# A change to a kernel

A Trainium2 kernel in raw Bass. Each change is traced through the code before it is run; then its result is given, and at the end why.

## The inputs

The reference program's inputs, by name, type and shape:

~~~text
x: float32 [128, 64, 128]
adj: int32 [128, 64, 64]
L0_gnn_W: float32 [128, 128]
L0_gnn_a_src: float32 [128]
L0_gnn_a_dst: float32 [128]
L0_ffn_Wr: float32 [128, 8]
L0_ffn_br: float32 [8]
L0_ffn_ln_g: float32 [8, 128]
L0_ffn_ln_b: float32 [8, 128]
L0_ffn_W1: float32 [8, 128, 512]
L0_ffn_b1: float32 [8, 512]
L0_ffn_W2: float32 [8, 512, 128]
L0_ffn_b2: float32 [8, 128]
L1_gnn_W: float32 [128, 128]
L1_gnn_a: float32 [256, 1]
L1_ffn_gate_w: float32 [128, 8]
L1_ffn_gate_b: float32 [8]
L1_ffn_W1: float32 [8, 128, 256]
L1_ffn_b1: float32 [8, 256]
L1_ffn_W2: float32 [8, 256, 128]
L1_ffn_b2: float32 [8, 128]
~~~

## The kernel

This version passes the check below. Parts that the changes do not touch are left out, as marked.

~~~python
from contextlib import ExitStack
import concourse.bass as bass
from concourse import mybir
ALU = mybir.AluOpType
ACT = mybir.ActivationFunctionType
AX_X = mybir.AxisListType.X
F32 = mybir.dt.float32
F16 = mybir.dt.float16
BF16 = mybir.dt.bfloat16
I32 = mybir.dt.int32
U32 = mybir.dt.uint32
P = 128
D = 128
NODES = 64
N_TOK = 128 * NODES
TILES = 8
BLK = TILES * P
NBLK = N_TOK // BLK
NE = 8
TOP = 2
GRP = 256
GT = GRP // P
NG = 72
CAP = N_TOK + GRP
SPARE = NG * GRP - N_TOK * TOP
ROWS = NE * CAP + SPARE
ROW_W = D + 2
NO_TOKEN = 4 * N_TOK
AHEAD = 4
SPAN = 2 * AHEAD
TURNS = NG // SPAN - 1
EPS = 1e-5
S_X, S_W, S_H = 1024.0, 64.0, 32.0
HID = [512, 256]
MASKED = [-1.0e9, -9.0e15]
BIG = 3.0e38
C_ID, C_TRI, C_REV, C_TOK, C_BASE, C_G, C_END = 0, 128, 256, 320, 328, 336, 336 + NG
class Chain:
    def __init__(self, eng, sem):
        self.eng, self.sem, self.base, self.k = eng, sem, 0, 0
    def did(self, ins):
        ins.then_inc(self.sem, 1)
        self.k += 1
    def wait(self):
        self.eng.wait_ge(self.sem, self.base + self.k)
    def loop(self, i, first, per):
        self.start = self.base + self.k
        self.base, self.k = self.start + (i - first) * per, 0
    def looped(self, turns, per):
        assert self.k == per, ("signals of a turn", self.k)
        self.base, self.k = self.start + turns * per, 0
def wait_past(eng, sem, value):
    if not (isinstance(value, int) and value <= 0):
        eng.wait_ge(sem, value)
class LayerSems:
    def __init__(self, sem, sems, L):
        self.x_in, self.taken, self.x_done = sems(f"x_in{L}"), sem(f"taken{L}"), sem(f"x_done{L}")
        self.st1, self.st2 = sem(f"st1_{L}"), sem(f"st2_{L}")
        self.xn_ready, self.xT_ps, self.xT_sb = sem(f"xn_ready{L}"), sem(f"xT_ps{L}"), sem(f"xT_sb{L}")
        self.e_ps, self.e_copied, self.e_ready = sem(f"e_ps{L}"), sem(f"e_copied{L}"), sem(f"e_ready{L}")
        self.hs_ps, self.hs_sb = sem(f"hs_ps{L}"), sem(f"hs_sb{L}")
        self.E_sb, self.ET_ps, self.ET_sb = sem(f"E_sb{L}"), sem(f"ET_ps{L}"), sem(f"ET_sb{L}")
        self.att_ps, self.att_sb = sem(f"att_ps{L}"), sem(f"att_sb{L}")
        self.xt_ready, self.xtT_ps, self.xtT_sb = sem(f"xt_ready{L}"), sem(f"xtT_ps{L}"), sem(f"xtT_sb{L}")
        self.lg_done, self.lg_copied, self.hot_ready = sem(f"lg_done{L}"), sem(f"lg_copied{L}"), sem(f"hot_ready{L}")
        self.rexp, self.rank_done = sem(f"rexp{L}"), sem(f"rank_done{L}")
        self.ff_ready, self.hi_ready = sem(f"ff_ready{L}"), sem(f"hi_ready{L}")
        self.slots_ready, self.x1w_ready = sem(f"slots_ready{L}"), sem(f"x1w_ready{L}")
        self.scattered, self.stored = sems(f"scattered{L}"), sems(f"stored{L}")
        self.tables, self.pads_out = sem(f"tables{L}"), sem(f"pads_out{L}")
        self.g_loaded, self.y_out = sems(f"g_loaded{L}_", AHEAD), sems(f"y_out{L}_", AHEAD)
        self.gT_ps, self.gT_sb = sem(f"gT_ps{L}"), sem(f"gT_sb{L}")
        self.h_ps, self.act_done, self.h_split = sem(f"h_ps{L}"), sem(f"act_done{L}"), sem(f"h_split{L}")
        self.y_done, self.y_ready, self.placed = sem(f"y_done{L}"), sem(f"y_ready{L}"), sem(f"placed{L}")
def block_at(i, d):
    return 2 * i + d, d % 2, i + d // 2
DVE_SIGNALS = [108, 112]
def gnn_moe_kernel(nc, x, adj, gW0, a_src, a_dst, Wr0, br0, ln_g, ln_b, W1_0, b1_0, W2_0, b2_0,
                   gW1, a_1, Wr1, br1, W1_1, b1_1, W2_1, b2_1, consts, out):
    NC = [h // P for h in HID]
    row_buf = [nc.dram_tensor(f"row_buf{L}", [ROWS, ROW_W], F32, kind="Internal").ap() for L in range(2)]
    x1_buf = [nc.dram_tensor(f"x1_buf{L}", [N_TOK, ROW_W], F32, kind="Internal").ap() for L in range(2)]
    y_buf = [nc.dram_tensor(f"y_buf{L}", [TOP * N_TOK, D], F32, kind="Internal").ap() for L in range(2)]
    Wr, br, b2 = [Wr0, Wr1], [br0, br1], [b2_0, b2_1]
    W1, W2 = [W1_0, W1_1], [W2_0, W2_1]
    with ExitStack() as ctx:
        def sb(name, shape, dt=F32):
            return ctx.enter_context(nc.sbuf_tensor(name, shape, dt))
        def sem(name):
            return ctx.enter_context(nc.semaphore(name))
        def sems(name, n=2):
            return [sem(f"{name}{k}") for k in range(n)]
        cst = sb("cst", [P, C_END])
        ident = cst[:, C_ID:C_ID + P]
# ... lines 95 to 118 left out
        half_bits = sb("half_bits", [P, 2 * TILES], I32)
        rstd1, nmr1 = sb("rstd1", [P, 2 * TILES]), sb("nmr1", [P, 2 * TILES])
        rstd2, nmr2 = sb("rstd2", [P, TILES]), sb("nmr2", [P, TILES])
        xn = sb("xn", [P, TILES, D])
        xnT = sb("xnT", [P, TILES, P])
        xt = sb("xt", [P, TILES, D])
        xtT = sb("xtT", [P, TILES, P])
        keep = sb("keep", [P, TILES * NODES])
        e_sb = sb("e_sb", [P, TILES * NODES])
        e_act = sb("e_act", [P, TILES * NODES])
        e_msk = sb("e_msk", [P, TILES * NODES])
        e_max = sb("e_max", [P, TILES])
        e_dif = sb("e_dif", [P, TILES * NODES])
        pair_e = sb("pair_e", [P, TILES, P])
        pair_eT = sb("pair_eT", [P, TILES, P])
        h_sb = sb("h_sb", [P, TILES, D])
        sum_sb, rinv = sb("sum_sb", [P, TILES]), sb("rinv", [P, TILES])
        h_new = sb("h_new", [P, TILES, D])
        lg_raw = sb("lg_raw", [P, TILES, NE])
        x1w = [sb(f"x1w{q}", [P, TILES, ROW_W]) for q in range(2)]
        xff = sb("xff", [P, TILES, D])
        pay = [sb(f"pay{q}", [P, TILES, ROW_W]) for q in range(2)]
        slot = [sb(f"slot{q}", [P, TOP, TILES], U32) for q in range(2)]
        tok_run = sb("tok_run", [P, TILES])
        base_run = [sb(f"base_run{L}", [P, NE]) for L in range(2)]
        lg, eq1, ca, lg2, eq2, cb = (sb(n, [P, TILES, NE]) for n in ("lg", "eq1", "ca", "lg2", "eq2", "cb"))
        l_max, r1, l_max2, r2 = (sb(n, [P, TILES]) for n in ("l_max", "r1", "l_max2", "r2"))
        hot = sb("hot", [P, TOP, TILES, NE])
        hot_any = sb("hot_any", [P, TILES, NE], BF16)
        rx = sb("rx", [P, TILES, NE + 1])
        rex = sb("rex", [P, TILES, NE + 1])
        den = sb("den", [P, TILES])
        pos = sb("pos", [P, TILES, NE])
        hot_pos = sb("hot_pos", [P, TOP, TILES, NE])
        slot_f = sb("slot_f", [P, TOP, TILES])
        pad_row = sb("pad_row", [P, ROW_W])
        fin_x = [t[:, :, :] for t in (*xin, *x1w, *pay)]
        fin_y = [[yin[q][:, k, :, :] for k in range(TOP)] for q in range(2)] + \
                [[h_sb[:, :, :], h_new[:, :, :]], [pair_e[:, :, :], pair_eT[:, :, :]]]
        cnt, ng_e, one8, cum = (sb(n, [P, NE]) for n in ("cnt", "ng_e", "one8", "cum"))
        cnt_i, end_i = sb("cnt_i", [P, NE], I32), sb("end_i", [P, NE], I32)
        past = sb("past", [P, NG, NE])
        past_n = sb("past_n", [P, NG, NE])
        grp_e, grp_b, grp_c, grp_r = (sb(n, [P, NG]) for n in ("grp_e", "grp_b", "grp_c", "grp_r"))
        grp_ei, grp_ri = sb("grp_ei", [P, NG], I32), sb("grp_ri", [P, NG], I32)
        g_in = [sb(f"g_in{k}", [P, GT, ROW_W]) for k in range(AHEAD)]
        g_xT = [sb(f"g_xT{q}", [P, 2, GRP], F16) for q in range(2)]
        g_act = [t[:, :, :].rearrange("p t d -> p (t d)").rearrange("p (c r) -> p c r", c=4) for t in (xn, xt)]
        g_h = [t[:, :, :].rearrange("p t d -> p (t d)").bitcast(F16).rearrange("p (h c r) -> p h c r", h=2, c=4)
               for t in (xnT, xtT)] + [sb(f"g_h{k}", [P, 2, 4, GRP], F16)[:, :, :, :] for k in (2, 3)]
        g_y = [sb(f"g_y{k}", [P, GT, D]) for k in range(AHEAD)]
        g_k = sb("g_k", [P, GT])
        g_row = [sb(f"g_row{k}", [P, GT]) for k in range(AHEAD)]
        g_dst = [sb(f"g_dst{k}", [P, GT], U32) for k in range(AHEAD)]
        bank = [ctx.enter_context(nc.psum_tensor(f"bank{k}", [P, 512], F32)) for k in range(8)]
        lg_ps = bank[7][:, 0:TILES * NE]
        rank_ps = bank[7][:, 64:64 + TILES * NE]
        tot_ps = bank[7][:, 128:128 + NE]
        cst_in, vec_in, gw_in, rt_in = sem("cst_in"), sem("vec_in"), sem("gw_in"), sem("rt_in")
        stage_in, stage_used = sem("stage_in"), sem("stage_used")
        set_ready, vecT_ps, vec_ready, set_ps, set_sb, ttl_ps = (
            sem("set_ready"), sem("vecT_ps"), sem("vec_ready"), sem("set_ps"), sem("set_sb"), sem("ttl_ps"))
        dve_chain = sem("dve_chain")
        bw_ps, pool_turns = sem("bw_ps"), sem("pool_turns")
        spare_out = sem("spare_out")
        w_ready = sems("w_ready")
        fin_in, fin_done, out_st = sems("fin_in", NBLK), sem("fin_done"), sems("out_st", NBLK)
        SL = []
        for L in range(2):
            s = LayerSems(sem, sems, L)
            SL.append(s)
        block = ctx.enter_context(nc.Block())
        def table_values(eng, table, g, n, top):
            at = table[0:1, g:g + n] if isinstance(g, int) else table[0:1, bass.ds(g, n)]
            return nc.values_load_multi_w_load_instructions(at, engines=[eng], min_val=0, max_val=top,
                skip_runtime_bounds_check_because="the table's values are clamped to this range when it is made")[1]
        per = 2
# ... lines 196 to 198 left out
        def _(sp):
            sp.dma_start(cst[:, :], consts).then_inc(cst_in, 16)
            rows = [(b1_0.rearrange("e (c p) -> (e c) p", p=P), V_B1[0]), (b1_1.rearrange("e (c p) -> (e c) p", p=P), V_B1[1]),
                    (ln_g, V_G), (ln_b, V_B), (a_src.unsqueeze(0), V_A), (a_dst.unsqueeze(0), V_A + 1),
                    (a_1.rearrange("(k p) o -> k (p o)", p=P), V_A + 2)]
            for src, at in rows:
                sp.dma_start(vec_rows[at:at + src.shape[0], :], src).then_inc(vec_in, 16)
            sp.dma_start(gw[0][:, :], gW0).then_inc(gw_in, 16)
            sp.dma_start(gw[1][:, :], gW1).then_inc(gw_in, 16)
            tok3 = lambda ap, n: ap[bass.ds(n * BLK, BLK), :].rearrange("(t p) w -> p t w", p=P)
            def load_early(L, n, q):
                sp.dma_start(adj_in[q][:, :, :], tok3(adj, n)).then_inc(SL[L].x_in[q], 16)
                load_results(L, n, q)
            def load_results(L, n, q):
                s = SL[L]
                if L == 1:
                    for k in range(TOP):
                        sp.dma_start(yin[q][:, k, :, :], y_buf[0][bass.ds(n * BLK + k * N_TOK, BLK), :].rearrange(
                            "(t p) w -> p t w", p=P)).then_inc(s.x_in[q], 16)
            def load_x(L, n, q):
                if L == 0:
                    sp.dma_start(xin[q][:, :, 0:D], tok3(x, n)).then_inc(SL[L].x_in[q], 16)
                else:
                    sp.dma_start(xin[q][:, :, :], tok3(x1_buf[0], n)).then_inc(SL[L].x_in[q], 16)
            def store(L, n, q):
                sp.wait_ge(SL[L].x1w_ready, n + 1)
                sp.dma_start(tok3(x1_buf[L], n), x1w[q][:, :, :]).then_inc(SL[L].stored[q], 16)
            stages = [(out_v[0], NE * HID[0]), (hid_v[0], NE * HID[0]), (out_v[1], NE * HID[1]), (hid_v[1], NE * HID[1])]
            def load_stage(m):
                if m:
                    sp.wait_ge(stage_used, m)
                src, width = stages[m]
                sp.dma_start(w_stage[:, 0:width].rearrange("p (a b) -> p a b", a=src.shape[1]), src).then_inc(stage_in, 16)
            def blocks(L):
# ... lines 233 to 245 left out
                def step(i, d):
                    n, q, turn = block_at(i, d)
                    if isinstance(n, int) and n < 0 or not isinstance(n, int) or n + 3 < NBLK:
                        sp.wait_ge(s.taken, n + 2)
                        load_early(L, n + 3, (q + 1) % 2)
                    if not isinstance(n, int) or 0 <= n < NBLK - 2:
                        sp.wait_ge(s.x_done, n + 1)
                        load_x(L, n + 2, q)
                    if not isinstance(n, int) or n >= 1:
                        store(L, n - 1, (q + 1) % 2)
# ... lines 256 to 280 left out
                def load_group(g, k):
                    r = sp.value_load(grp_ri[0:1, bass.ds(g, 1)], min_val=0, max_val=ROWS - GRP)
                    sp.dma_start(g_in[k][:, :, :], row_buf[L][bass.ds(r, GRP), :].rearrange("(t p) w -> p t w", p=P)
                                 ).then_inc(s.g_loaded[k], 16)
# ... lines 285 to 292 left out
            def all_written(L):
                for k in range(AHEAD):
                    sp.wait_ge(SL[L].y_out[k], 16 * GT * NG // AHEAD)
            def all_stored(L):
                for q in range(2):
                    sp.wait_ge(SL[L].stored[q], 16 * NBLK // 2)
# ... lines 299 to 309 left out
            def last_x(n):
                sp.dma_start(fin_x[n % len(fin_x)], tok3(x1_buf[1], n)).then_inc(fin_in[n], 16)
            def last_results(n):
                for k in range(TOP):
                    sp.dma_start(fin_y[n % len(fin_y)][k], y_buf[1][n * BLK + k * N_TOK:(n + 1) * BLK + k * N_TOK, :].rearrange(
                        "(t p) w -> p t w", p=P)).then_inc(fin_in[n], 16)
# ... lines 316 to 331 left out
        def _(pool):
            for L in range(2):
                s = SL[L]
                with pool.Fori(0, NBLK // per) as i:
                    for q in range(2):
                        pool.wait_ge(s.slots_ready, per * i + q + 1)
                        pool.sem_inc(pool_turns, 1)
                        for k in range(TOP):
                            for t in range(TILES):
                                pool.indirect_dma_start(
                                    row_buf[L][:, :], bass.IndirectOffsetOnAxis(ap=slot[q][:, k, t:t + 1], axis=0),
                                    pay[q][:, t, :], None).then_inc(s.scattered[q], 16)
                with pool.Fori(0, NG // AHEAD) as i:
                    for k in range(AHEAD):
                        pool.wait_ge(s.y_ready, AHEAD * i + k + 1)
                        pool.sem_inc(pool_turns, 1)
                        for t in range(GT):
                            pool.indirect_dma_start(
                                y_buf[L][:, :], bass.IndirectOffsetOnAxis(ap=g_dst[k][:, t:t + 1], axis=0),
                                g_y[k][:, t, :], None, bounds_check=TOP * N_TOK - 1, oob_is_err=False
                            ).then_inc(s.y_out[k], 16)
        @block.tensor
        def _(pe):
            pe.wait_ge(vec_in, 16 * 7)
            pe.wait_ge(cst_in, 16)
            nc.tensor.transpose(bank[0][:, 0:68], vec_rows[:, :], ident[0:68, 0:68]).then_inc(vecT_ps, 1)
            pe.wait_ge(gw_in, 32)
            for L in range(2):
                last = nc.tensor.transpose(bank[1][:, L * P:(L + 1) * P], gw[L][:, :], ident)
            last.then_inc(set_ps, 1)
            pe.wait_ge(vec_ready, 1)
            for k in range(4):
                lhsT = gw[0] if k < 2 else gwT[1]
                last = nc.tensor.matmul(bank[2][:, k * NODES:(k + 1) * NODES], lhsT[:, :], att_vec[:, k, :],
                                        start=True, stop=True)
            last.then_inc(ttl_ps, 1)
            pe.wait_ge(set_sb, 1)
            pe.wait_ge(rt_in, 16 * 6)
            def transpose_tiles(src, done):
                for t in range(TILES):
                    last = nc.tensor.transpose(bank[t // 4][:, (t % 4) * P:(t % 4 + 1) * P], src[:, t, :], ident)
                    if t % 4 == 3:
                        last.then_inc(done, 1)
            def transpose_input(L, n):
                pe.wait_ge(SL[L].xn_ready, n + 1)
                transpose_tiles(xn, SL[L].xT_ps)
            def features(L, n):
                s = SL[L]
                w_h = gwT[0] if L == 0 else gw[1]
                pe.wait_ge(s.xT_sb, 2 * n + 2)
                halves = xnT[:, :, :].rearrange("p t (g j) -> p t g j", g=2)
                for g in range(2):
                    nc.tensor.matmul(bank[2][g * NODES:(g + 1) * NODES, :], to_score[:, 2 * L + 1, :], halves[:, :, g, :],
                                     start=True, stop=False, skip_group_check=True)
                for t in range(TILES):
                    last = nc.tensor.matmul(bank[2][:, t * NODES:(t + 1) * NODES], xnT[:, t, :], to_score[:, 2 * L, :],
                                            start=False, stop=(t == TILES - 1), skip_group_check=True)
                last.then_inc(s.e_ps, 1)
                for t in range(TILES):
                    last = nc.tensor.matmul(bank[3 + t // 4][:, (t % 4) * P:(t % 4 + 1) * P], xnT[:, t, :], w_h[:, :],
                                            start=True, stop=True)
                last.then_inc(s.hs_ps, 1)
            def transpose_exps(L, n):
                pe.wait_ge(SL[L].E_sb, n + 1)
                transpose_tiles(pair_e, SL[L].ET_ps)
            def attention(L, n):
                s = SL[L]
                pe.wait_ge(s.hs_sb, n + 1)
                for t in range(TILES):
                    if t % 4 == 0:
                        pe.wait_ge(s.ET_sb, 2 * n + 1 + t // 4)
                    last = nc.tensor.matmul(bank[5 + t // 4][:, (t % 4) * P:(t % 4 + 1) * P], pair_eT[:, t, :], h_sb[:, t, :],
                                            start=True, stop=True)
                last.then_inc(s.att_ps, 1)
            def ranks(L, n):
                s = SL[L]
                pe.wait_ge(s.hot_ready, n + 1)
                hot_v = hot_any[:, :, :].rearrange("p t e -> p (t e)")
                nc.tensor.matmul(rank_ps, tri16[:, :], hot_v, start=True, stop=False, skip_group_check=True)
                for d in range(1, TILES):
                    nc.tensor.matmul(rank_ps[:, d * NE:], ones16[:, :], hot_v[:, 0:(TILES - d) * NE],
                                     start=False, stop=(d == TILES - 1), skip_group_check=True)
                for t in range(TILES):
                    last = nc.tensor.matmul(tot_ps, ones16[:, :], hot_v[:, t * NE:(t + 1) * NE],
                                            start=(t == 0), stop=(t == TILES - 1), skip_group_check=True)
                last.then_inc(s.rank_done, 1)
            def transpose_x1(L, n):
                pe.wait_ge(SL[L].xt_ready, n + 1)
                transpose_tiles(xt, SL[L].xtT_ps)
            def logits(L, n):
                s = SL[L]
                pe.wait_ge(s.xtT_sb, 2 * n + 2)
                for t in range(TILES):
                    last = nc.tensor.matmul(lg_ps[:, t * NE:(t + 1) * NE], xtT[:, t, :], wr[L][:, :], start=True, stop=True)
                last.then_inc(s.lg_done, 1)
            def blocks(L):
                def step(n, first=False, last=False):
                    if not first:
                        logits(L, n - 1)
                    transpose_exps(L, n)
                    attention(L, n)
                    if not last:
                        transpose_input(L, n + 1)
                    if not first:
                        ranks(L, n - 1)
                    if not last:
                        features(L, n + 1)
                    transpose_x1(L, n)
                transpose_input(L, 0)
                features(L, 0)
                step(0, first=True)
                with pe.Fori(0, NBLK // per - 1) as i:
                    for d in (1, 2):
                        step(per * i + d)
                step(NBLK - 1, last=True)
                logits(L, NBLK - 1)
                ranks(L, NBLK - 1)
            def groups(L):
                s = SL[L]
                x_ps = [bank[b][:, 0:GRP].bitcast(F16).rearrange("p (h n) -> p h n", h=2) for b in (4, 7)]
                def to_feature_rows(k, turn):
                    q, turn = k % 2, SPAN // AHEAD * turn + k // AHEAD
                    pe.wait_ge(s.g_loaded[k % AHEAD], 16 * (turn + 1))
                    rows16 = g_in[k % AHEAD][:, :, :].bitcast(F16)
                    for hl in range(2):
                        for t in range(GT):
                            last = nc.tensor.transpose(x_ps[q][:, hl, t * P:(t + 1) * P],
                                                       rows16[:, t, hl * D:(hl + 1) * D], ident16[:, :])
                    last.then_inc(s.gT_ps, 1)
                def experts(g, n):
                    return table_values(mybir.EngineType.PE, grp_ei, g, n, NE - 1)
                def up(g, q, e):
                    wait_past(pe, s.act_done, (g - 1) * NC[L])
                    pe.wait_ge(s.gT_sb, g + 1)
                    w = w1[L][:, :, :, :].rearrange("p e a h -> p (e a h)")
                    for c in range(NC[L]):
                        dst = bank[2 * q + c // 2][:, (c % 2) * GRP:(c % 2 + 1) * GRP]
                        for m, (wp, xp) in enumerate(((0, 0), (0, 1), (1, 0))):
                            last = nc.tensor.matmul(dst, w[:, bass.ds(e * (2 * HID[L]) + (wp * HID[L] + c * P), P)],
                                                    g_xT[q][:, xp, :], start=(m == 0), stop=(m == 2))
                        if c % 2:
                            last.then_inc(s.h_ps, 1)
                def down(g, k, e):
                    w = w2[L][:, :, :, :, :].rearrange("p e c a d -> p (e c a d)")
                    wait_past(pe, s.y_ready, g - 1)
                    hid = g_h[k % AHEAD]
                    pe.wait_ge(s.h_split, (NC[L] // 2) * (g + 1))
                    for t in range(GT):
                        m = 0
# ... lines 481 to 487 left out
                    last.then_inc(s.y_done, 1)
                pe.wait_ge(s.tables, 1)
                pe.wait_ge(w_ready[L], 1)
                for k in range(2):
                    to_feature_rows(k, 0)
# ... lines 493 to 496 left out
                def turn(i, last=False):
                    es = experts(SPAN * i, SPAN if last else SPAN + 2)
                    for k in range(SPAN):
                        g = SPAN * i + k
                        if not last or k + 3 < SPAN:
                            to_feature_rows(k + 3, i)
                        if not last or k + 2 < SPAN:
                            up(g + 2, k % 2, es[k + 2])
                        down(g, k, es[k])
                turn(0)
                with pe.Fori(1, TURNS) as i:
                    turn(i)
                turn(TURNS, last=True)
            for L in range(2):
                blocks(L)
                if L == 0:
                    pe.wait_ge(stage_in, 32)
                    for e in range(NE):
                        for c in range(NC[0]):
                            k = e * NC[0] + c
                            last = nc.tensor.matmul(bank[0][:, k:k + 1], w_stage[:, e * HID[0] + c * P:e * HID[0] + (c + 1) * P],
                                                    vec_cols[:, V_B + e:V_B + e + 1], start=True, stop=True)
                    last.then_inc(bw_ps, 1)
                groups(L)
        @block.scalar
        def _(act):
            act.wait_ge(set_sb, 1)
            def copy_bank(b, dst, k, func=ACT.Copy):
                return nc.scalar.activation(dst[:, 4 * k:4 * k + 4, :], bank[b + k][:, :].rearrange("p (t d) -> p t d", d=P), func)
            def copy_transposed(n, ps, dst, copied):
                for k in range(2):
                    act.wait_ge(ps, 2 * n + 1 + k)
                    copy_bank(0, dst, k).then_inc(copied, 1)
            def normalise(dst, src, rstd, nmr, at):
                for t in range(TILES):
                    last = nc.scalar.activation(dst[:, t, :], src[:, t, :], ACT.Identity, bias=nmr[:, at + t:at + t + 1],
                                                scale=rstd[:, at + t:at + t + 1])
                return last
            def norm_input(L, n, q):
                act.wait_ge(SL[L].st1, n + 1)
                normalise(xn, xin[q][:, :, 0:D], rstd1, nmr1, 0).then_inc(SL[L].xn_ready, 1)
            def copy_logits(L, n):
                act.wait_ge(SL[L].lg_done, n + 1)
                nc.scalar.activation(lg_raw[:, :, :], lg_ps.rearrange("p (t e) -> p t e", e=NE), ACT.Copy).then_inc(SL[L].lg_copied, 1)
            def attention(L, n, first):
                s = SL[L]
                act.wait_ge(s.e_ready, n + 1)
                for g in range(2):
                    r = slice(g * NODES, (g + 1) * NODES)
                    last = nc.scalar.activation(pair_e[r, :, r], e_dif[r, :].rearrange("p (t j) -> p t j", j=NODES), ACT.Exp)
                last.then_inc(s.E_sb, 1)
                if not first:
                    copy_logits(L, n - 1)
                copy_transposed(n, s.ET_ps, pair_eT, s.ET_sb)
            def input_columns(L, n):
                copy_transposed(n, SL[L].xT_ps, xnT, SL[L].xT_sb)
            def copy_scores(L, n):
                s = SL[L]
                act.wait_ge(s.e_ps, n + 1)
                nc.scalar.activation(e_sb[:, :], bank[2][:, :], ACT.Copy).then_inc(s.e_copied, 1)
            def copy_features(L, n):
                s = SL[L]
                act.wait_ge(s.hs_ps, n + 1)
                copy_bank(3, h_sb, 0)
                copy_bank(3, h_sb, 1).then_inc(s.hs_sb, 1)
            def expert_norm(L, n):
                act.wait_ge(SL[L].st1, n + 3)
                normalise(xff, xt, rstd1, nmr1, TILES).then_inc(SL[L].ff_ready, 1)
            def high_parts(L, n, q, turn):
                s = SL[L]
                if L == 0:
                    act.wait_ge(s.ff_ready, n + 1)
                wait_past(act, s.scattered[q], 16 * TOP * TILES * turn)
                nc.scalar.activation(pay[q][:, :, :].bitcast(F16)[:, :, 0:D], (xff if L == 0 else xt)[:, :, :],
                                     ACT.Copy, scale=S_X).then_inc(s.hi_ready, 1)
            def router(L, n):
                act.wait_ge(SL[L].hot_ready, n + 1)
                nc.scalar.activation(rex[:, :, :], rx[:, :, :], ACT.Exp).then_inc(SL[L].rexp, 1)
            def blocks(L):
                s = SL[L]
                def step(i, d, first=False, last=False):
                    n, q, turn = block_at(i, d)
                    attention(L, n, first)
                    if L == 1 and not first:
                        high_parts(L, *block_at(i, d - 1))
                    if not last:
                        norm_input(L, n + 1, (q + 1) % 2)
                    if L == 1:
                        act.wait_ge(s.att_ps, n + 1)
                        copy_bank(5, h_new, 0, ACT.Relu)
                        copy_bank(5, h_new, 1, ACT.Relu).then_inc(s.att_sb, 1)
                    if not last:
                        input_columns(L, n + 1)
                    if not first:
                        router(L, n - 1)
                        if L == 0:
                            expert_norm(L, n - 1)
                            high_parts(L, *block_at(i, d - 1))
                    if not last:
                        copy_scores(L, n + 1)
                    act.wait_ge(s.st2, n + 1)
                    wait_past(act, s.hi_ready, n)
                    normalise(xt, x1w[q][:, :, 0:D], rstd2, nmr2, 0).then_inc(s.xt_ready, 1)
                    if not last:
                        copy_features(L, n + 1)
                    copy_transposed(n, s.xtT_ps, xtT, s.xtT_sb)
# ... lines 603 to 606 left out
                step(0, 0, first=True)
                with act.Fori(0, NBLK // per - 1) as i:
                    for d in (1, 2):
                        step(i, d)
# ... lines 611 to 616 left out
            def groups(L):
                s = SL[L]
                x_ps = [bank[b][:, 0:GRP].bitcast(F16).rearrange("p (h n) -> p h n", h=2) for b in (4, 7)]
                def copy_x(g, q):
                    act.wait_ge(s.gT_ps, g + 1)
                    nc.scalar.activation(g_xT[q][:, :, :], x_ps[q], ACT.Copy).then_inc(s.gT_sb, 1)
                def gelu(g, q, e):
                    wait_past(act, s.h_split, (g - 1) * (NC[L] // 2))
                    for c in range(NC[L]):
                        if c % 2 == 0:
                            act.wait_ge(s.h_ps, NC[L] // 2 * g + c // 2 + 1)
                        nc.scalar.activation(g_act[q][:, c, :], bank[2 * q + c // 2][:, (c % 2) * GRP:(c % 2 + 1) * GRP],
                                             ACT.Gelu, bias=b1_cols[L][:, bass.ds(e * NC[L] + c, 1)],
                                             scale=1.0 / (S_X * S_W)).then_inc(s.act_done, 1)
                def experts(g, n):
                    return table_values(mybir.EngineType.Activation, grp_ei, g, n, NE - 1)
                act.wait_ge(s.tables, 1)
                act.wait_ge(w_ready[L], 1)
                for k in range(2):
                    copy_x(k, k)
# ... lines 637 to 640 left out
                def turn(i, last=False):
                    n = SPAN - 2 if last else SPAN
                    es = experts(SPAN * i + 2, n)
                    for k in range(n):
                        if not last or k < n - 1:
                            copy_x(SPAN * i + k + 3, (k + 1) % 2)
                        gelu(SPAN * i + k + 2, k % 2, es[k])
                with act.Fori(0, TURNS) as i:
                    turn(i)
                turn(TURNS, last=True)
            for L in range(2):
                blocks(L)
                groups(L)
        @block.vector
        def _(dve):
            ch = Chain(dve, dve_chain)
            V = nc.vector
            V.memset(ones16[:, :], 1.0)
            V.memset(one8[:, :], 1.0)
            V.memset(pair_e[:, :, :], 0.0)
            ch.did(V.memset(pad_row[:, :], 0.0))
            ch.wait()
            V.memset(pad_row[:, D:D + 1], float(NO_TOKEN)).then_inc(set_ready, 1)
            dve.wait_ge(cst_in, 16)
            V.tensor_copy(ident16[:, :], ident)
            V.tensor_copy(tri16[:, :], cst[:, C_TRI:C_TRI + P])
            V.tensor_copy(tok_run[:, :], cst[:, C_TOK:C_TOK + TILES])
            for L in range(2):
                V.tensor_copy(base_run[L][:, :], cst[:, C_BASE:C_BASE + NE])
            dve.wait_ge(vecT_ps, 1)
            ch.did(V.tensor_copy(vec_cols[:, :], bank[0][:, 0:68]))
            ch.wait()
            V.tensor_scalar(gain[:, :], vec_cols[:, V_G:V_G + NE], S_W, None, ALU.mult)
            V.tensor_copy(b1_cols[1][:, :], vec_cols[:, V_B1[1]:V_B1[1] + NE * NC[1]])
            V.tensor_copy(att_vec[:, :, :], vec_cols[:, V_A:V_A + 4].unsqueeze(2).to_broadcast([P, 4, NODES]))
            dve.wait_ge(set_ps, 1)
            V.tensor_copy(gwT[0][:, :], bank[1][:, 0:P])
            V.tensor_copy(gwT[1][:, :], bank[1][:, P:2 * P]).then_inc(vec_ready, 1)
            dve.wait_ge(ttl_ps, 1)
            V.tensor_copy(to_score[:, :, :], bank[2][:, 0:4 * NODES].rearrange("p (k j) -> p k j", j=NODES)).then_inc(set_sb, 1)
            dve.wait_ge(set_sb, 1)
            dve.wait_ge(rt_in, 16 * 6)
            rev = cst[:, C_REV:C_REV + TILES * NE].rearrange("p (t e) -> p t e", e=NE)
            bc = lambda ap: ap.unsqueeze(2).to_broadcast([P, TILES, NE])
            def statistics(srcs, rstd, nmr, beside):
                def pause():
                    next(beside, None)
                    ch.wait()
                W = TILES * len(srcs)
                for m, src in enumerate(srcs):
# ... lines 691 to 721 left out
            def finish_steps(beside):
                for _ in beside:
                    ch.wait()
            def add_experts(src, y):
                for k in range(TOP):
                    for t in range(TILES):
                        last = V.scalar_tensor_tensor(src[:, t, 0:D], y[k][:, t, :], src[:, t, D + k:D + k + 1],
                                                      src[:, t, 0:D], ALU.mult, ALU.add)
                    if k == 0:
                        ch.did(last)
                        ch.wait()
                return last
            def scores(L, n):
                s = SL[L]
                dve.wait_ge(s.e_copied, n + 1)
                ch.did(V.scalar_tensor_tensor(e_act[:, :], e_sb[:, :], 0.2, e_sb[:, :], ALU.mult, ALU.max))
                ch.wait()
                ch.did(V.scalar_tensor_tensor(e_msk[:, :], keep[:, :], MASKED[L], e_act[:, :], ALU.add, ALU.min))
                ch.wait()
                e3 = e_msk[:, :].rearrange("p (t j) -> p t j", j=NODES)
                ch.did(V.tensor_reduce(e_max[:, :], e3, AX_X, ALU.max))
                ch.wait()
                V.tensor_tensor(e_dif[:, :].rearrange("p (t j) -> p t j", j=NODES), e3,
                                e_max[:, :].unsqueeze(2).to_broadcast([P, TILES, NODES]), ALU.subtract).then_inc(s.e_ready, 1)
            def take_in(L, n, q, turn):
                s = SL[L]
                dve.wait_ge(s.x_in[q], (32 if L == 0 else 64) * (turn + 1))
                if L == 1:
                    ch.did(add_experts(xin[q], [yin[q][:, k, :, :] for k in range(TOP)]))
                    ch.wait()
                V.tensor_scalar(keep[:, :], adj_in[q][:, :, :].rearrange("p t j -> p (t j)"), 0.0, BIG,
                                ALU.not_equal if L == 0 else ALU.is_gt, ALU.mult).then_inc(s.taken, 1)
            def add_attention(L, n, q, turn, beside):
                s = SL[L]
                dve.wait_ge(s.E_sb, n + 1)
                ch.did(V.tensor_reduce(sum_sb[:, :], pair_e[:, :, :], AX_X, ALU.add))
                ch.wait()
                ch.did(V.reciprocal(rinv[:, :], sum_sb[:, :]))
                dve.wait_ge(s.att_ps if L == 0 else s.att_sb, n + 1)
                wait_past(dve, s.stored[q], 16 * turn)
                ch.wait()
                for t in range(TILES):
                    att = bank[5 + t // 4][:, (t % 4) * P:(t % 4 + 1) * P] if L == 0 else h_new[:, t, :]
                    last = V.scalar_tensor_tensor(x1w[q][:, t, 0:D], att, rinv[:, t:t + 1], xin[q][:, t, 0:D], ALU.mult, ALU.add)
                last.then_inc(s.x_done, 1)
                dve.wait_ge(s.x_done, n + 1)
                statistics([x1w[q][:, :, 0:D]], rstd2, nmr2, beside).then_inc(s.st2, 1)
            def route(L, n, q, turn):
                s = SL[L]
                for _ in range(3):
                    yield
                dve.wait_ge(s.lg_copied, n + 1)
                wait_past(dve, s.scattered[q], 16 * TOP * TILES * turn)
                V.tensor_copy(pay[q][:, :, D], tok_run[:, :])
                ch.did(V.tensor_tensor(lg[:, :, :], lg_raw[:, :, :],
                                       br_bc[L][:, :].unsqueeze(1).to_broadcast([P, TILES, NE]), ALU.add))
                yield
                for k, (val, vmax, eq, cand, cmax) in enumerate(((lg, l_max, eq1, ca, r1), (lg2, l_max2, eq2, cb, r2))):
                    ch.did(V.tensor_reduce(vmax[:, :], val[:, :, :], AX_X, ALU.max))
                    yield
                    ch.did(V.tensor_tensor(eq[:, :, :], val[:, :, :], bc(vmax[:, :]), ALU.is_equal))
                    yield
                    ch.did(V.tensor_tensor(cand[:, :, :], eq[:, :, :], rev, ALU.mult))
                    yield
                    ch.did(V.tensor_reduce(cmax[:, :], cand[:, :, :], AX_X, ALU.max))
                    yield
                    ch.did(V.tensor_tensor(hot[:, k, :, :], cand[:, :, :], bc(cmax[:, :]), ALU.is_equal))
# ... lines 789 to 795 left out
                V.tensor_tensor(rx[:, :, NE], l_max2[:, :], l_max[:, :], ALU.subtract)
                V.tensor_tensor(hot_any[:, :, :], hot[:, 0, :, :], hot[:, 1, :, :], ALU.add).then_inc(s.hot_ready, 1)
            def low_parts(L, n, q):
                ff, pay16 = (xff if L == 0 else xt), pay[q][:, :, :].bitcast(F16)
                dve.wait_ge(SL[L].hi_ready, n + 1)
                return V.scalar_tensor_tensor(pay16[:, :, D:2 * D], ff[:, :, :], S_X, pay16[:, :, 0:D], ALU.mult, ALU.subtract)
# ... lines 802 to 825 left out
            def blocks(L):
                s = SL[L]
                def statistics_of(n, q, has_input, has_ff, beside):
                    srcs = [xin[q][:, :, 0:D]] if has_input else []
                    if has_ff:
                        dve.wait_ge(s.xt_ready, n - 1)
                        srcs.append(xt)
                    at = 0 if has_input else TILES
                    if srcs:
                        statistics(srcs, rstd1[:, at:], nmr1[:, at:], beside).then_inc(s.st1, 1)
                    finish_steps(beside)
                def step(i, d):
# ... lines 838 to 864 left out
            def group_tables(L):
# ... lines 866 to 869 left out
                ch.did(V.tensor_tensor(cnt[:, :], base_run[L][:, :], base0, ALU.subtract))
                ch.wait()
                ch.did(V.tensor_scalar(cnt_i[:, :], cnt[:, :], float(GRP - 1), None, ALU.add))
                ch.wait()
                ch.did(V.tensor_scalar(cnt_i[:, :], cnt_i[:, :], 8, None, ALU.logical_shift_right))
                ch.wait()
                ch.did(V.tensor_copy(ng_e[:, :], cnt_i[:, :]))
                ch.wait()
                ch.did(V.tensor_tensor_scan(cum[:, :], one8[:, :], ng_e[:, :], 0.0, ALU.mult, ALU.add))
                ch.wait()
                g_no = cst[:, C_G:C_G + NG]
                wide = [P, NG, NE]
                ch.did(V.tensor_tensor(past[:, :, :], cum[:, :].unsqueeze(1).to_broadcast(wide),
                                       g_no.unsqueeze(2).to_broadcast(wide), ALU.is_le))
                ch.wait()
                V.tensor_reduce(grp_e[:, :], past[:, :, :], AX_X, ALU.add)
                ch.did(V.tensor_tensor(past_n[:, :, :], past[:, :, :], ng_e[:, :].unsqueeze(1).to_broadcast(wide), ALU.mult))
                ch.wait()
                ch.did(V.tensor_reduce(grp_b[:, :], past_n[:, :, :], AX_X, ALU.add))
                ch.wait()
                V.tensor_scalar(grp_r[:, :], grp_e[:, :], float(CAP), None, ALU.mult)
                ch.did(V.tensor_tensor(grp_c[:, :], g_no, grp_b[:, :], ALU.subtract))
                ch.wait()
                V.tensor_scalar(grp_ei[:, :], grp_e[:, :], float(NE - 1), None, ALU.min)
                ch.did(V.scalar_tensor_tensor(grp_b[:, :], grp_c[:, :], float(GRP), grp_r[:, :], ALU.mult, ALU.add))
                ch.wait()
                V.tensor_copy(grp_ri[:, :], grp_b[:, :]).then_inc(s.tables, 1)
            def split_second(L):
                dve.wait_ge(stage_in, 16 * (2 * L + 1))
                st = w_stage[:, 0:NE * NC[L] * D].rearrange("p (ec d) -> p ec d", d=D)
                hi, lo = (w2[L][:, :, :, k, :].rearrange("p e c d -> p (e c) d") for k in range(2))
                ch.did(V.tensor_scalar(hi, st, S_W, None, ALU.mult))
                ch.wait()
                V.scalar_tensor_tensor(lo, st, S_W, hi, ALU.mult, ALU.subtract).then_inc(stage_used, 1)
            def split_first(L):
# ... lines 905 to 908 left out
                for part in range(2):
# ... lines 910 to 916 left out
                    if part == 0:
                        ch.did(last)
                        ch.wait()
                last.then_inc(w_ready[L], 1)
                dve.wait_ge(w_ready[L], 1)
                V.memset(g_k[:, :], 0.0).then_inc(stage_used, 1)
                dve.wait_ge(stage_used, 2 * (L + 1))
            def groups(L):
                s = SL[L]
                half = NC[L] // 2
                def place(g, k, turn):
                    dve.wait_ge(s.g_loaded[k], 16 * (turn + 1))
                    wait_past(dve, s.placed, g)
                    ch.did(V.tensor_scalar(g_k[:, :], g_in[k][:, :, D + 1], grp_e[:, bass.ds(g, 1)], float(N_TOK),
                                           ALU.not_equal, ALU.mult))
                    ch.wait()
                    V.tensor_tensor(g_row[k][:, :], g_k[:, :], g_in[k][:, :, D], ALU.add).then_inc(s.placed, 1)
                def split(g, k):
                    part = [slice(2 * hf, 2 * hf + 2) for hf in range(half)]
                    a = g_act[k % 2]
                    for hf in range(half):
                        dve.wait_ge(s.act_done, NC[L] * g + 2 * hf + 2)
                        ch.did(V.tensor_scalar(g_h[k][:, 0, part[hf], :], a[:, part[hf], :], S_H, None, ALU.mult))
                    for hf in range(half):
                        if hf == 0:
                            ch.wait()
                        V.scalar_tensor_tensor(g_h[k][:, 1, part[hf], :], a[:, part[hf], :], S_H,
                                               g_h[k][:, 0, part[hf], :], ALU.mult, ALU.subtract).then_inc(s.h_split, 1)
                def experts(g, n):
                    return table_values(mybir.EngineType.DVE, grp_ei, g, n, NE - 1)
                def finish(g, k, turn, e):
                    wait_past(dve, s.y_out[k], 16 * GT * turn)
                    dve.wait_ge(s.placed, g + 1)
                    V.tensor_copy(g_dst[k][:, :], g_row[k][:, :])
                    dve.wait_ge(s.y_done, g + 1)
                    flat = b2_bc[L][:, :, :].rearrange("p e d -> p (e d)")
                    V.scalar_tensor_tensor(g_y[k][:, :, :], bank[5 + k % 2][:, 0:GT * D].rearrange("p (t d) -> p t d", d=D),
                                           1.0 / (S_H * S_W), flat[:, bass.ds(e * D, D)].unsqueeze(1).to_broadcast([P, GT, D]),
                                           ALU.mult, ALU.add).then_inc(s.y_ready, 1)
                for k in range(2):
                    place(k, k, 0)
# ... lines 958 to 960 left out
                def turn(i, last=False):
                    es = experts(SPAN * i, SPAN)
                    for k in range(SPAN):
                        g, a = SPAN * i + k, (k + 2) % AHEAD
                        if not last or k + 2 < SPAN:
                            place(g + 2, a, per_turn * i + (k + 2) // AHEAD)
                            split(g + 2, a)
                        finish(g, k % AHEAD, per_turn * i + k // AHEAD, es[k])
# ... lines 969 to 984 left out
_INS = ['x', 'adj', 'L0_gnn_W', 'L0_gnn_a_src', 'L0_gnn_a_dst', 'L0_ffn_Wr', 'L0_ffn_br', 'L0_ffn_ln_g', 'L0_ffn_ln_b',
        'L0_ffn_W1', 'L0_ffn_b1', 'L0_ffn_W2', 'L0_ffn_b2', 'L1_gnn_W', 'L1_gnn_a', 'L1_ffn_gate_w', 'L1_ffn_gate_b',
        'L1_ffn_W1', 'L1_ffn_b1', 'L1_ffn_W2', 'L1_ffn_b2']
def kernel(**inputs):
# ... lines 989 to 994 left out
    for name in _INS:
# ... lines 996 to 999 left out
        args.append(nc.dram_tensor(f"in_{name}_dram", a.shape, _mybir.dt.from_np(a.dtype), kind="ExternalInput").ap())
# ... lines 1001 to 1003 left out
    c[:, C_REV:C_REV + TILES * NE] = _np.tile(NE - _np.arange(NE), TILES)
# ... lines 1005 to 1008 left out
    args.append(nc.dram_tensor("in_consts_dram", c.shape, F32, kind="ExternalInput").ap())
    args.append(nc.dram_tensor("out_0_dram", (N_TOK, D), F32, kind="ExternalOutput").ap())
# ... lines 1011 to 1014 left out
~~~

## The check

Each version is built for the chip and then run in the instruction-level simulator with its race detector on. The run must end, and the outputs must be finite and agree with the reference within bounds. A version can fail by a data race, a semaphore race, a deadlock, NaN or inf, wrong values, a read of memory that it has not written, or a refusal by the build. The simulator fills memory that was never written with NaN and refuses most reads of bytes that still belong to an earlier tile. The race detector takes semaphore waits and drains, with what follows from them, as order. Queue order serves between TensorE's matmuls and transposes, except in the row-tile case below; on another engine it does not order a compute instruction's write after an earlier compute instruction's read, whatever the distance. It also counts as data races, when nothing orders them, two engines on one PSUM bank and 32-partition quadrant, reads included; two matmuls from different row tiles of one tiling mode into one bank and quadrant; and two Pool instructions in which different Q7 cores both read or both write the same 16 partitions, the cores being counted from each operand's start partition. A wait on an engine's compute instruction covers its earlier compute instructions. Most reads of SBUF or PSUM bytes last written under another tensor's name are refused, padding included.

## Change 1, to the kernel above

~~~diff
--- before.py
+++ after.py
@@ -74,7 +74,7 @@
         self.y_done, self.y_ready, self.placed = sem(f"y_done{L}"), sem(f"y_ready{L}"), sem(f"placed{L}")
 def block_at(i, d):
     return 2 * i + d, d % 2, i + d // 2
-DVE_SIGNALS = [108, 112]
+DVE_SIGNALS = [106, 110]
 def gnn_moe_kernel(nc, x, adj, gW0, a_src, a_dst, Wr0, br0, ln_g, ln_b, W1_0, b1_0, W2_0, b2_0,
                    gW1, a_1, Wr1, br1, W1_1, b1_1, W2_1, b2_1, consts, out):
     NC = [h // P for h in HID]
@@ -131,8 +131,8 @@
         e_dif = sb("e_dif", [P, TILES * NODES])
         pair_e = sb("pair_e", [P, TILES, P])
         pair_eT = sb("pair_eT", [P, TILES, P])
-        h_sb = sb("h_sb", [P, TILES, D])
-        sum_sb, rinv = sb("sum_sb", [P, TILES]), sb("rinv", [P, TILES])
+        h_sb = sb("h_sb", [P, TILES, D + 1])
+        rinv = sb("rinv", [P, TILES])
         h_new = sb("h_new", [P, TILES, D])
         lg_raw = sb("lg_raw", [P, TILES, NE])
         x1w = [sb(f"x1w{q}", [P, TILES, ROW_W]) for q in range(2)]
@@ -154,7 +154,7 @@
         pad_row = sb("pad_row", [P, ROW_W])
         fin_x = [t[:, :, :] for t in (*xin, *x1w, *pay)]
         fin_y = [[yin[q][:, k, :, :] for k in range(TOP)] for q in range(2)] + \
-                [[h_sb[:, :, :], h_new[:, :, :]], [pair_e[:, :, :], pair_eT[:, :, :]]]
+                [[h_sb[:, :, 0:D], h_new[:, :, :]], [pair_e[:, :, :], pair_eT[:, :, :]]]
         cnt, ng_e, one8, cum = (sb(n, [P, NE]) for n in ("cnt", "ng_e", "one8", "cum"))
         cnt_i, end_i = sb("cnt_i", [P, NE], I32), sb("end_i", [P, NE], I32)
         past = sb("past", [P, NG, NE])
@@ -174,6 +174,9 @@
         lg_ps = bank[7][:, 0:TILES * NE]
         rank_ps = bank[7][:, 64:64 + TILES * NE]
         tot_ps = bank[7][:, 128:128 + NE]
+        att_parts = [(bank[b][:, at:at + m * (D + 1)].rearrange("p (t d) -> p t d", d=D + 1), t, m)
+                     for b, at, t, m in ((5, 0, 0, 3), (6, 0, 3, 3), (7, 128 + NE, 6, 2))]
+        att_tile = [att[:, k, :] for att, t, m in att_parts for k in range(m)]
         cst_in, vec_in, gw_in, rt_in = sem("cst_in"), sem("vec_in"), sem("gw_in"), sem("rt_in")
         stage_in, stage_used = sem("stage_in"), sem("stage_used")
         set_ready, vecT_ps, vec_ready, set_ps, set_sb, ttl_ps = (
@@ -400,7 +403,7 @@
                 for t in range(TILES):
                     if t % 4 == 0:
                         pe.wait_ge(s.ET_sb, 2 * n + 1 + t // 4)
-                    last = nc.tensor.matmul(bank[5 + t // 4][:, (t % 4) * P:(t % 4 + 1) * P], pair_eT[:, t, :], h_sb[:, t, :],
+                    last = nc.tensor.matmul(att_tile[t], pair_eT[:, t, :], h_sb[:, t, :],
                                             start=True, stop=True)
                 last.then_inc(s.att_ps, 1)
             def ranks(L, n):
@@ -433,6 +436,7 @@
                     if not last:
                         transpose_input(L, n + 1)
                     if not first:
+                        pe.wait_ge(SL[L].x_done if L == 0 else SL[L].att_sb, n + 1)
                         ranks(L, n - 1)
                     if not last:
                         features(L, n + 1)
@@ -522,7 +526,7 @@
         def _(act):
             act.wait_ge(set_sb, 1)
             def copy_bank(b, dst, k, func=ACT.Copy):
-                return nc.scalar.activation(dst[:, 4 * k:4 * k + 4, :], bank[b + k][:, :].rearrange("p (t d) -> p t d", d=P), func)
+                return nc.scalar.activation(dst[:, 4 * k:4 * k + 4, 0:D], bank[b + k][:, :].rearrange("p (t d) -> p t d", d=P), func)
             def copy_transposed(n, ps, dst, copied):
                 for k in range(2):
                     act.wait_ge(ps, 2 * n + 1 + k)
@@ -579,12 +583,13 @@
                     attention(L, n, first)
                     if L == 1 and not first:
                         high_parts(L, *block_at(i, d - 1))
+                    if L == 1:
+                        act.wait_ge(s.att_ps, n + 1)
+                        for att, t, m in att_parts:
+                            last_copy = nc.scalar.activation(h_new[:, t:t + m, :], att[:, :, 0:D], ACT.Relu)
+                        last_copy.then_inc(s.att_sb, 1)
                     if not last:
                         norm_input(L, n + 1, (q + 1) % 2)
-                    if L == 1:
-                        act.wait_ge(s.att_ps, n + 1)
-                        copy_bank(5, h_new, 0, ACT.Relu)
-                        copy_bank(5, h_new, 1, ACT.Relu).then_inc(s.att_sb, 1)
                     if not last:
                         input_columns(L, n + 1)
                     if not first:
@@ -658,6 +663,7 @@
             V.memset(ones16[:, :], 1.0)
             V.memset(one8[:, :], 1.0)
             V.memset(pair_e[:, :, :], 0.0)
+            V.memset(h_sb[:, :, D:D + 1], 1.0)
             ch.did(V.memset(pad_row[:, :], 0.0))
             ch.wait()
             V.memset(pad_row[:, D:D + 1], float(NO_TOKEN)).then_inc(set_ready, 1)
@@ -753,15 +759,14 @@
                                 ALU.not_equal if L == 0 else ALU.is_gt, ALU.mult).then_inc(s.taken, 1)
             def add_attention(L, n, q, turn, beside):
                 s = SL[L]
-                dve.wait_ge(s.E_sb, n + 1)
-                ch.did(V.tensor_reduce(sum_sb[:, :], pair_e[:, :, :], AX_X, ALU.add))
-                ch.wait()
-                ch.did(V.reciprocal(rinv[:, :], sum_sb[:, :]))
                 dve.wait_ge(s.att_ps if L == 0 else s.att_sb, n + 1)
+                for att, t, m in att_parts:
+                    last = V.reciprocal(rinv[:, t:t + m], att[:, :, D])
+                ch.did(last)
                 wait_past(dve, s.stored[q], 16 * turn)
                 ch.wait()
                 for t in range(TILES):
-                    att = bank[5 + t // 4][:, (t % 4) * P:(t % 4 + 1) * P] if L == 0 else h_new[:, t, :]
+                    att = att_tile[t][:, 0:D] if L == 0 else h_new[:, t, :]
                     last = V.scalar_tensor_tensor(x1w[q][:, t, 0:D], att, rinv[:, t:t + 1], xin[q][:, t, 0:D], ALU.mult, ALU.add)
                 last.then_inc(s.x_done, 1)
                 dve.wait_ge(s.x_done, n + 1)
~~~

### Trace

1. Hunks in order.
- `DVE_SIGNALS`: [108, 112] becomes [106, 110].
- `h_sb` becomes [P, 8, 129]; `sum_sb` goes.
- `fin_y` slices `h_sb` to 0:D.
- `att_parts`/`att_tile` place attention tiles 0-2 in bank 5, 3-5 in bank 6, and 6-7 in bank 7 from column 136.
- The attention matmul writes `att_tile[t]`, 129 columns.
- A PE wait is added before `ranks(L, n - 1)`: `x_done` for L=0, `att_sb` for L=1.
- `copy_bank` writes 0:D.
- The L=1 ACT copy of attention moves ahead of `norm_input`, in three pieces.
- A memset puts 1.0 in column D of `h_sb`.
- `add_attention` drops the `E_sb` wait and the reduce. It takes three reciprocals from PSUM, for both layers.

2. Signal counts. Removed are `ch.did(V.tensor_reduce(...))` and `ch.did(V.reciprocal(...))`; added is one `ch.did(last)`. That is minus 1 per block, and with two blocks in a turn minus 2. 108 to 106 and 112 to 110 both agree.

3. Shapes. Banks 5 and 6 hold 3*129 = 387 fp32 columns. Bank 7 holds `lg_ps` 0-63, `rank_ps` 64-127, `tot_ps` 128-135 and attention 136-393, all under 512. Each matmul stays in one bank. The reciprocal reads one fp32 PSUM input and writes SBUF, which VectorE may do. SBUF use per partition changes by +32 bytes for `h_sb` and -32 for `sum_sb`.

4. Is column D written before it is read? `V.memset(h_sb[:, :, D:D + 1], 1.0)` precedes the `set_sb` increment on DVE. An intervening `ch.wait()` on a later DVE instruction covers it, and PE waits `set_sb`. ACT's copies touch only 0:D. The product's column D is the row sum of the exponentials; the off-diagonal blocks of `pair_e` are zero from the memset. The values are right. `last_results` overwrites `h_sb` 0:D only for the final pass.

5. Accumulation bits in bank 7. The attention's `start=True` clears the bits of the whole bank. It runs between `logits(n-1)`, whose groups are closed, and `ranks(n-1)`, which opens its own with `start=True`. No group is open across another's start, so the sums survive.

6. Bank 7, PE attention against ACT `copy_logits(n-1)`. ACT issues `copy_logits` before `copy_transposed(n, s.ET_ps, pair_eT, s.ET_sb)`. PE reaches tiles 6 and 7 only after `ET_sb >= 2n+2`. For n=1 that is 4, signalled after ACT's logits copy for block 0. This is ordered.

7. Reuse of the attention banks. `logits(n-1)` at the head of PE step n waits `xtT_sb >= 2n`. That follows `xt_ready`, which follows `st2(n-1)`, which DVE signals after its reads for block n-1. In step 0 there is no `ranks`, and `transpose_x1(0)` waits `xt_ready`. These reads end before the next writes.

8. L=0, `ranks(n-1)` against DVE's attention reads. PE waits `x_done >= n+1`, signalled by the last `scalar_tensor_tensor` that reads PSUM, so earlier DVE instructions are covered too. Could this deadlock? `x_done` needs `att_ps(n)`, already issued on PE, and `stored`, which concerns an older block. The generator beside `add_attention` is advanced only after `x_done`. No cycle is visible in the printed lines.

9. L=1, moved ACT copy. Its wait on `att_ps >= n+1` needs `ET_sb` and `hs_sb`, both signalled earlier by ACT. `h_new` was last read by DVE for block n-1, and ACT passed `st2 >= n` in its previous step. There is neither a cycle nor an overwrite.

10. L=1, `ranks(n-1)` against DVE. Who reads bank 7 after attention(n)? ACT does, ending with `last_copy.then_inc(s.att_sb, 1)`. DVE does as well: `dve.wait_ge(s.att_ps if L == 0 else s.att_sb, n + 1)` followed by `last = V.reciprocal(rinv[:, t:t + m], att[:, :, D])`. The third piece reads bank 7, columns 264 and 393, on all 128 partitions. PE's new wait for L=1 is `att_sb >= n+1`, the very value that releases DVE. For n=1, `att_sb = 2` frees both DVE's reciprocals and PE's `nc.tensor.matmul(rank_ps, tri16[:, :], hot_v, ...)` on bank 7.

11. Does another wait on PE order them? Before `ranks(n-1)` PE has `xn_ready >= n+2` from `transpose_input(n+1)`, and `hot_ready >= n`. The DVE `step` is left out, so its order has to come from constraints on the printed parts.
- `rank_ps` of n-1 must be read by DVE before `logits(n)` writes bank 7. PE's route to that is `xtT_sb(n)`, through ACT's waits, of which the latest DVE signal is `st2(n)`.
- That read needs `ranks(n-1)`, which follows `transpose_input(n+1)` on PE, which needs `st1(n+1)` through `norm_input`.
- So `statistics_of(n+1)` precedes the rank read, which precedes `st2(n)` at the end of `add_attention(n)`. The statistics call therefore stands before `add_attention(n)`.
- `statistics_of` ends with `finish_steps(beside)`, while `add_attention` drains nothing. `route(n-1)`, with well over a dozen yields, fits beside the former, and the rank read beside the latter. `hot_ready(n-1)` then comes before DVE's reciprocals of block n. The exact pairing is an inference, since those lines are left out.

12. With that order, `hot_ready` and `xn_ready` say nothing about the reciprocals, which come later on DVE. `x_done` would, but for L=1 PE does not wait for it before `ranks`. The next PE wait that covers them is `xt_ready`, after `ranks` and `features`. The Trainium skill's page "PSUM — Partial Sum Buffer" says a TensorE write and a VectorE access to one bank and quadrant at once raise a collision even at disjoint columns. Disjoint columns 64-135 and 264/393 do not rescue this.

13. Remaining places. Removing DVE's `E_sb` wait is harmless, as DVE no longer reads `pair_e`, and ACT's next rewrite follows PE's transposes through `ET_ps`. In L=1, DVE's reads of banks 5 and 6 meet no PE write until the next attention. ACT's reads of banks 5-7 finish before `att_sb`, so ACT and DVE do not meet there.

14. Weighing. Counts, shapes, accumulation and L=0 ordering hold. The fault is in layer 1 from block 1 on: DVE's reciprocal of bank 7 and PE's rank matmuls are both released by `att_sb`, with nothing between them. No earlier failure appears in layer 0 or the build. The forecast is a data race on PSUM bank 7; the only reservation is the omitted DVE `step`, which could hold `hot_ready` back past the reciprocals.

Verdict before the run: it fails with a data race (chance of passing: 13 in 100).

### Result

The version failed with a data race.

~~~text
PsumBankConflict: PSUM bank conflict (core 0): PE WRITE(bank7) and the earlier DVE READ(bank7) both use PSUM bank 7, partitions 0-31, and nothing orders them: the earlier instruction is DVE instruction #1718 and engine PE is only synchronized with DVE instructions through #1714.
Prior Instruction I-10136 : DVE Reciprocal out=[dt.float32@rinv_set+6:[[8, 128], [1, 2]]] in=[dt.float32@bank7_set+264:[[512, 128], [129, 2]]]  update:S[dve_chain]++1
Current Instruction I-4738 :  PE Matmult wait:S[hot_ready1]>=R[PE_tmp_4707] out=[dt.float32@bank7_set+64:[[512, 128], [1, 64]]] in=[dt.bfloat16@hot_any_set:[[64, 128], [1, 64]], dt.bfloat16@tri16_set:[[128, 128], [1, 128]]] start_tensor_calc=True stop_tensor_calc=False tile_size=(128, 128) tile_position=(0, 0) 
~~~

## Trying a fix

Steps 10 and 12 found this fault. The message's earlier DVE `Reciprocal` reads `bank7` from +264, the third `att_parts` piece; the current PE `Matmult`, waiting on `hot_ready1`, writes `rank_ps` at +64. PE knows DVE only through #1714, not #1718. Layer 1 needs the `x_done` wait too.

~~~diff
--- before.py
+++ after.py
@@ -437,5 +437,5 @@
                         transpose_input(L, n + 1)
                     if not first:
-                        pe.wait_ge(SL[L].x_done if L == 0 else SL[L].att_sb, n + 1)
+                        pe.wait_ge(SL[L].x_done, n + 1)
                         ranks(L, n - 1)
                     if not last:
~~~

`x_done` follows all three reciprocals on DVE, and in layer 1 it also follows `att_sb`, so both readers of bank 7 finish before `ranks`. The risk is a deadlock if the omitted layer 1 `step` needs `rank_done` of block n-1 before `x_done` of block n. The message shows a reciprocal ahead of the rank matmul, and `stored` likely concerns an older block, so that risk looks small. No chain count or space changes. Chance of passing: 90 in 100.

The patched version passed the check.

The pass confirms that layer 1's `x_done` wait closes the race without a deadlock; the patched version was not run on a chip. It cures the fault, but adds more order than needed: in layer 1 PE also waits for DVE's `stored` wait and eight `scalar_tensor_tensor` instructions, which read `h_new` and not PSUM. That overlap with `ranks` is given up. The printed lines show no other place to mend.

## Why change 1 failed

The deciding rule is in the check and on the Trainium skill's PSUM page: a TensorE write and a VectorE read in one bank and quadrant must be ordered, even at disjoint columns. By that page a chip whose timing overlaps them raises `PSUM_COLLISION`, ends with status 1004 and mostly gives the reader wrong data.

Before the change, attention used banks 5 and 6, and layer 1's DVE took the product only from `h_new`.

The trace in hindsight. The verdict before the run was right. Steps 10 and 12 decided it, and both hold: one release for reader and writer, and no later PE wait before `ranks` that covers the read. Step 11 inferred the order inside the left-out DVE `step`, and step 14 kept it as a reservation. The message settles that doubt, since it finds the reciprocal beyond what the PE had followed of the DVE. The signal counts of step 2 stand on recount, and the patched version passed with them. The trace named no second fault, and none showed in the last run.

To carry over. When PSUM data moves into a bank that another engine writes, list every reader per layer. Where the reads must come before the write, make the writer wait, for each reading engine, on a signal that its last read or a later compute instruction of that engine raises, or on one that follows from such a signal. The signal that only releases the reader is not enough.
